# A change to a kernel

A Trainium2 kernel in raw Bass. Each change is traced through the code before it is run; then its result is given, and at the end why.

## The inputs

From the reference program:

~~~python
kernel_name = 'mk_xattn_ffn_d2_seqx_r4_f63f3b'
~~~

The reference program's inputs, by name, type and shape:

~~~text
x: float32 [32, 128, 256]
ctx_1024: float32 [32, 128, 256]
L0_xattn_Wq: float32 [256, 256]
L0_xattn_bq: float32 [256]
L0_xattn_Wk: float32 [256, 256]
L0_xattn_bk: float32 [256]
L0_xattn_Wv: float32 [256, 256]
L0_xattn_bv: float32 [256]
L0_xattn_Wo: float32 [256, 256]
L0_xattn_bo: float32 [256]
L0_ffn_w_freq_real: float32 [256, 256]
L0_ffn_w_freq_imag: float32 [256, 256]
L0_ffn_bias: float32 [256]
L1_xattn_w_qk: float32 [256, 512]
L1_xattn_b_qk: float32 [512]
L1_xattn_w_value: float32 [256, 256]
L1_xattn_b_value: float32 [256]
L1_xattn_w_off: float32 [256, 128]
L1_xattn_b_off: float32 [128]
L1_xattn_w_attw: float32 [256, 64]
L1_xattn_b_attw: float32 [64]
L1_xattn_w_out: float32 [256, 256]
L1_xattn_b_out: float32 [256]
L1_ffn_w_gate: float32 [768, 256]
L1_ffn_w_up: float32 [768, 256]
L1_ffn_w_down: float32 [256, 768]
~~~

## The kernel

This version passes the check below. Parts that the changes do not touch are left out, as marked.

~~~python
from contextlib import ExitStack
import numpy as np
import concourse.bass as bass
from concourse import mybir
F32 = mybir.dt.float32
BF16 = mybir.dt.bfloat16
I16 = mybir.dt.int16
U16 = mybir.dt.uint16
U32 = mybir.dt.uint32
ALU = mybir.AluOpType
ACT = mybir.ActivationFunctionType
AX = mybir.AxisListType
B, L, D = 32, 128, 256
# ... lines 14 to 17 left out
I = 768
IC = I // 128
WBLK = 32
QUAD = 4
NQ = B // QUAD
# ... lines 23 to 28 left out
PAIRS = NQ * TURN
# ... lines 30 to 47 left out
HALVES = 2 * NQ
NS = 11
UPS = 3 * NQ
# ... lines 51 to 120 left out
def by_quad(engine, step):
    for t in range(NQ):
        step(t, t % 2)
def before_last(t):
    return not isinstance(t, int) or t < NQ - 1
def at(b, n=1):
    return bass.ds(b, n) if not isinstance(b, int) else slice(b, b + n)
def build(nc, x, ctx_in, wq, wk, wv, wo, bq, bk, bv, bo, wfr, wfi, bf, wval, bval, woff, boff,
# ... lines 129 to 132 left out
    up_far = nc.dram_tensor("up_far", (128, NQ, IC, QUAD * L), F32, kind="Internal").ap()
    with ExitStack() as ctx:
        def sem(name):
            return ctx.enter_context(nc.semaphore(name))
        def sb(name, shape, dt=F32, scope=ctx):
            return scope.enter_context(nc.sbuf_tensor(name, shape, dt))
        pair = [ctx.enter_context(nc.psum_tensor(f"pair{i}", [128, 2, 512], F32)) for i in range(4)]
        bank = [pair[i // 2][:, i % 2, :] for i in range(8)]
        big = sb("big", [128, 7, 128])
        FWD, SAME, CROSS, MA, MB, INV, IDN = (big[:, i, :] for i in range(7))
        stats = sb("stats", [128, B, 6])
        lnt = sb("lnt", [128, 5, B])
        ends = sb("ends", [128, 2, B])
        rstd, nmr = sb("rstd", [128, B]), sb("nmr", [128, B])
        half = sb("half", [128, B])
        sampling = ExitStack()
        down_a = sb("down_a", [128, 2, QUAD * L], F32, sampling)
        sampling.close()
        xn = sb("xn", [128, 4, D])
# ... lines 152 to 157 stand in the diff
        upq_place = ExitStack()
        upq = sb("upq", [128, 4, IC, 256], I16, upq_place)
        upq_place.close()
        wgT = sb("wgT", [128, DC, I])
        wuT = sb("wuT", [128, DC, I])
        wdT = sb("wdT", [128, IC, D])
        x_sb = sb("x_sb", [128, B, D])
# ... lines 165 to 172 stand in the diff
        gq_place = ExitStack()
        gq = sb("gq", [128, 4, IC, 256], I16, gq_place)
        up_stage = sb("up_stage", [128, 3, 2, QUAD * L], F32, gq_place)
        gq_place.close()
        hid = sb("hid", [128, 4, IC, 128], F32, ffn)
        xn4 = sb("xn4", [128, 2, D], F32, ffn)
        ffn.close()
        small_f = sb("small_f", [3, 2, 128])
        small = sb("small", [3, 2, 128], BF16)
# ... lines 182 to 244 left out
        rows = sb("rows", [128, NQ, SLOTS, QUAD * L], BF16, ctx_place)
# ... lines 246 to 248 left out
        v63 = sb("v63", [QUAD * H, NQ, D], F32, lay1)
        w63T = sb("w63T", [QUAD * H, NQ, L], F32, lay1)
# ... lines 251 to 285 left out
        wtr_done, wcol_done, what_mm, what_done = sem("wtr_done"), sem("wcol_done"), sem("what_mm"), sem("what_done")
        pa_done, pb_done, inv_done, oT_copied = sem("pa_done"), sem("pb_done"), sem("inv_done"), sem("oT_copied")
        wo_done, x1_done = sem("wo_done"), sem("x1_done")
        xn2_ready, tr2_done, tr2_copied, mm2_done, x2_done = (
            sem("xn2_ready"), sem("tr2_done"), sem("tr2_copied"), sem("mm2_done"), sem("x2_done"))
        stored = sem("stored")
        load_g, deq_step, gw_turned, gw_kept = sem("load_g"), sem("deq_step"), sem("gw_turned"), sem("gw_kept")
        xn4_done, ends_done, xq_ready, xq_turned, xq_kept = (
            sem("xn4_done"), sem("ends_done"), sem("xq_ready"), sem("xq_turned"), sem("xq_kept"))
# ... lines 295 to 303 stand in the diff
        mm3_done, v_kept, off_kept = sem("mm3_done"), sem("v_kept"), sem("off_kept")
        v63_mm, v63_kept = sem("v63_mm"), sem("v63_kept")
        wstep, logit_ready, exp_done = sem("wstep"), sem("logit_ready"), sem("exp_done")
        ccx_ready, w63_ready = sem("ccx_ready"), sem("w63_ready")
        load_sel, sel_ready = sem("load_sel"), sem("sel_ready")
        parts_turned, w63_turned, hi_done, res_done, mid_done, lo_done, w63_kept = (
            sem("parts_turned"), sem("w63_turned"), sem("hi_done"), sem("res_done"), sem("mid_done"), sem("lo_done"), sem("w63_kept"))
        rows_kept = [sem("rows_kept_act"), sem("rows_kept_dve")]
        edge_ready, edge_used = sem("edge_ready"), sem("edge_used")
        down_mm, up_mm, down_done, hat_done, taken = (
            sem("down_mm"), sem("up_mm"), sem("down_done"), sem("hat_done"), sem("taken"))
        attT_copied, out_mm, x3_done, vz_clear, vz_ready = (
            sem("attT_copied"), sem("out_mm"), sem("x3_done"), sem("vz_clear"), sem("vz_ready"))
        parts_clear, summed = sem("parts_clear"), sem("summed")
        left_used = sem("left_used")
        def at_seq(b):
            return bass.ds(b * L, L) if not isinstance(b, int) else slice(b * L, (b + 1) * L)
        def at_tokens(t):
            return bass.ds(t * QUAD * L, QUAD * L) if not isinstance(t, int) else slice(t * QUAD * L, (t + 1) * QUAD * L)
# ... lines 323 to 329 stand in the diff
            engine.wait_ge(sig_done, h + 1)
# ... lines 331 to 337 stand in the diff
            return parts[:, g % 2, :, k * SIDES:(k + 1) * SIDES]
        def turned_parts(g):
            return parts[:, g % 2].rearrange("p (b n h) s -> p b n (h s)", b=SG, n=SLOTS)
        def tile_of(n, i):
            q, c, flip, pp, a = n // 16, n // 8 % 2, n // 4 % 2, n // 2 % 2, n % 2
            r = a ^ flip
            return q, c, r, pp, a, 2 * a + i, 32 * ((2 * i + r) % 4)
        def last_of_sum(k):
            return k // 2 * 4 + 2 + k % 2
# ... lines 347 to 352 left out
        def _(sp):
            def load(i):
                sp.dma_start(x_sb[:, i * XL:(i + 1) * XL, :], xr[:, i * XL:(i + 1) * XL, :]).then_inc(load_x[i], 16)
                sp.dma_start(c_sb[:, i * XL:(i + 1) * XL, :], cr[:, i * XL:(i + 1) * XL, :]).then_inc(load_ctx[i], 16)
            load(0)
            load(1)
            sp.wait_ge(bias_split, 4)
            for k in range(3):
                sp.dma_start(bias3[k:k + 1, :], bpart[:, k, :]).then_inc(bias_placed, 16)
            load(2)
            sp.dma_start(deq[:, 0].rearrange("p (c d) -> p c d", d=D), wgate.rearrange("(c p) d -> p c d", p=128)).then_inc(load_g, 16)
            sp.dma_start(deq[:, 1].rearrange("p (c d) -> p c d", d=D), wup.rearrange("(c p) d -> p c d", p=128)).then_inc(load_g, 16)
            sp.dma_start(deq[:, 2].rearrange("p (c d) -> p c d", d=I), wdown.rearrange("(c p) d -> p c d", p=128)).then_inc(load_g, 16)
            load(3)
            sp.dma_start(col[:], c_col).then_inc(load_l, 16)
            sp.dma_start(mask[:], c_mask).then_inc(load_l, 16)
            sp.dma_start(onat[:], woff.rearrange("(c p) n -> p c n", p=128)).then_inc(load_l, 16)
            sp.dma_start(wl1[:, :, 2 * HP:], watt.rearrange("(c p) n -> p c n", p=128)).then_inc(load_l, 16)
            sp.dma_start(wval_sb[:], wval.rearrange("(c p) n -> p c n", p=128)).then_inc(load_l, 16)
            sp.dma_start(wout_sb[:], wout.rearrange("(c p) n -> p c n", p=128)).then_inc(load_l, 16)
            for i in range(4, 8):
                load(i)
            sp.dma_start(fnat[:, 0], wfr.rearrange("(c p) n -> p c n", p=128)).then_inc(load_f, 16)
            sp.dma_start(fnat[:, 1], wfi.rearrange("(c p) n -> p c n", p=128)).then_inc(load_f, 16)
            sp.wait_ge(what_done, B // GRP)
            sp.dma_start(four[:], c_four).then_inc(load_f, 16)
            sp.wait_ge(gw_turned, 9)
            sp.dma_start(sel_f[:], c_sel).then_inc(load_sel, 16)
# ... lines 381 to 395 stand in the diff
                sp.dma_start(outr[:, i * 2:(i + 1) * 2, :], x_sb[:, i * 2:(i + 1) * 2, :]).then_inc(stored, 16)
            sp.wait_ge(stored, 16 * (B // 2))
        @block.gpsimd
        def _(pool):
            nc.gpsimd.memset(half[:], -0.5).then_inc(half_set, 1)
            def rstd_pow(n, part):
                p = LN_PARTS[n][part]
                pool.wait_ge(half_set, 3)
                pool.wait_ge(ln_step, 6 * (ln_before(n, part) + 1))
# ... lines 405 to 416 left out
            def product_b(b, s):
# ... lines 418 to 421 left out
                nc.gpsimd.tensor_tensor(
                    cross_sb[:, s, :].rearrange("p (h d) -> p h d", h=H),
                    vswap[:, s, :].rearrange("p (h d) -> p h d", h=H),
                    what[:, 1, at(b * H, H)].unsqueeze(2).broadcast_to([128, H, DH]),
                    ALU.mult).then_inc(pb_done, 1)
# ... lines 427 to 449 left out
            pool.wait_ge(v63_kept, NQ)
# ... lines 451 to 453 left out
            def part_heads(q, c):
                if q:
                    pool.wait_ge(taken, (q - 1) * 8 + c * 4 + 4)
                for r in range(2):
                    def heads(a):
                        return a[:, :, c * 128:(c + 1) * 128].rearrange("p b (m r d) -> p b m r d", r=2, d=DH)[:, :, :, r, :]
                    nc.gpsimd.tensor_copy(heads(vz[:, r]), heads(v_sb[:, at(q * QUAD, QUAD), :])).then_inc(vz_ready, 1)
            def edge(q):
                if q:
                    pool.wait_ge(edge_used, 2 * q)
                nc.gpsimd.tensor_tensor(v63m[:], v63[:, at(q), :].rearrange("p o d -> p (o d)"), mask[:, 0:D], ALU.mult).then_inc(edge_ready, 1)
                nc.gpsimd.tensor_tensor(w63m[:], w63T[:, at(q), :].broadcast_to([QUAD * H, QUAD, L]),
                                        mask[:, D:].unsqueeze(2).broadcast_to([QUAD * H, QUAD, L]), ALU.mult).then_inc(edge_ready, 1)
# ... lines 467 to 473 left out
            for q in range(NQ):
                for j in range(8):
# ... lines 476 to 479 left out
                    if j == 6 and q < NQ - 1:
                        part_heads(q + 1, 0)
                    if j == 7 and q < NQ - 1:
# ... lines 483 to 485 left out
            def widen(t, s, before=0):
                if before or late(t, 2):
                    pool.wait_ge(hid_mm, (before + t - 1) * IC)
                if not before:
                    pool.wait_ge(xq_kept, (t + 1) * QUAD)
                nc.gpsimd.tensor_copy(xqs[:, s], xqT[:, :, at_tokens(t)]).then_inc(xqs_ready, 1)
            for t in range(2):
                widen(t, t)
            for t in range(2, NQ):
# ... lines 495 to 505 stand in the diff
        @block.scalar
        def _(act):
            for i, src in enumerate((bq, bk, bv, bo, bf, bout, bval)):
                act.dma_start(brow[16 * i:16 * (i + 1), :], src.rearrange("(p n) -> p n", n=16)).then_inc(load_b, 16)
            for k in range(2):
                act.dma_start(brow[112 + 4 * k:116 + 4 * k, :], boff.rearrange("(p n k) -> k p n", k=2, n=16)[k],
                              allow_slow_non_contiguous=True).then_inc(load_b, 16)
            act.dma_start(brow[120:124, :], batt.rearrange("(p n) -> p n", n=16)).then_inc(load_b, 16)
            act.dma_start(big[:], c_big).then_inc(load_c, 16)
# ... lines 515 to 517 left out
            for i in range(4):
                act.wait_ge(wt_done, i + 1)
                nc.scalar.activation(wT[:, i], bank[i][:].rearrange("p (c o) -> p c o", c=DC), ACT.Copy).then_inc(wt_copied, 1)
            def copy_ft(b, s):
# ... lines 522 to 524 left out
                nc.scalar.activation(ft_sb[:, s].rearrange("p c t -> p (c t)"), bank[s][:], ACT.Copy).then_inc(ft_copied, 1)
            def copy_qv(b, s):
# ... lines 527 to 530 left out
                nc.scalar.activation(qq[:, s, 0, :], q, ACT.Copy)
                nc.scalar.activation(qq[0:64, s, 1, :], q[64:128], ACT.Copy)
                nc.scalar.activation(qq[64:128, s, 1, :], q[0:64], ACT.Copy).then_inc(q_copied, 1)
                nc.scalar.activation(vhat[:, at(b), :].rearrange("p o d -> p (o d)"), bank[4 + s][:, 0:D], ACT.Copy).then_inc(v_copied, 1)
            def roll_act(g, k):
# ... lines 536 to 538 left out
                if k == 1:
                    act.wait_ge(wtr_done, g + 1)
                    nc.scalar.activation(wcol[:, g * L:(g + 1) * L], bank[6][:, L:2 * L], ACT.Copy).then_inc(wcol_done, 1)
                if k == 2:
                    act.wait_ge(what_mm, g + 1)
                    nc.scalar.activation(what[:, :, g * L:(g + 1) * L], bank[7][:, 0:2 * L].rearrange("p (i n) -> p i n", i=2),
                                         ACT.Copy).then_inc(what_done, 1)
            def swap_v(b, s):
# ... lines 547 to 550 left out
                nc.scalar.activation(vswap[0:64, s, :], v[64:128], ACT.Copy)
                nc.scalar.activation(vswap[64:128, s, :], v[0:64], ACT.Copy).then_inc(v_swapped, 1)
            def keep_fold(i):
                act.wait_ge(fold_mm, i + 1)
                if i < 2:
                    nc.scalar.activation(pqT[:, i], bank[4 + i][:].rearrange("p (c o) -> p c o", c=DC), ACT.Copy).then_inc(fold_copied, 1)
                else:
                    nc.scalar.activation(fold[:], bank[6][:].rearrange("p (c o) -> p c o", c=DC), ACT.Copy).then_inc(fold_copied, 1)
            def keep_gw(i):
                act.wait_ge(gw_turned, i + 1)
                nc.scalar.activation((wgT, wuT, wdT)[i // 3][:].rearrange("p c o -> p (c o)")[:, (i % 3) * 512:(i % 3 + 1) * 512],
                                     bank[i % 2][:], ACT.Copy).then_inc(gw_kept, 1)
            def copy_oT(b, s):
# ... lines 564 to 566 left out
                nc.scalar.activation(oT[:, s].rearrange("p c t -> p (c t)"), bank[s][:, 0:D], ACT.Copy).then_inc(oT_copied, 1)
            def copy_tr2(b, s):
# ... lines 569 to 571 left out
                nc.scalar.activation(tr_sb[:, s].rearrange("p c t -> p (c t)"), bank[4 + s][:, 0:D], ACT.Copy).then_inc(tr2_copied, 1)
            def copy_tr3(b, s):
# ... lines 574 to 578 left out
                nc.scalar.activation(tr_sb[:, s].rearrange("p c t -> p (c t)"), bank[s][:, 0:D], ACT.Copy).then_inc(tr3_copied, 1)
                cT = bank[s][:, D:].rearrange("p (c t) -> p c t", c=DC)
                nc.scalar.activation(cdup[:, s].rearrange("p c (g j) -> p c g j", g=2),
                                     cT[:, :, JH:].unsqueeze(2).broadcast_to([128, DC, 2, JH]), ACT.Copy).then_inc(tr3_copied, 1)
                nc.scalar.activation(ctx63[:, :, at(b * H, H)], cT[:, :, JH - 1:JH].broadcast_to([128, DC, H]), ACT.Copy).then_inc(tr3_copied, 1)
            def keep_v(b, s):
                act.wait_ge(mm3_done, b + 1)
                nc.scalar.activation(v_sb[:, at(b), :].rearrange("p o d -> p (o d)"), bank[2 + s][:, 0:D], ACT.Copy).then_inc(v_kept, 1)
# ... lines 587 to 590 left out
                nc.scalar.activation(off[:, g % 2, j, :], bank[2 + s][:, D:D + 3 * HP], ACT.Copy).then_inc(off_kept, 1)
            def keep_w63():
                act.wait_ge(w63_turned, 1)
                for u in range(2):
                    nc.scalar.activation(w63T[:].rearrange("p (g u) t -> p g u t", u=2)[:, :, u, :],
                                         bank[0][u * QUAD * H:(u + 1) * QUAD * H, :].rearrange("p (g t) -> p g t", t=L), ACT.Copy).then_inc(w63_kept, 1)
# ... lines 597 to 599 left out
            def first_part(g):
# ... lines 601 to 603 left out
                nc.scalar.activation(part_rows(g, 0), ccx_rows(g), ACT.Copy).then_inc(hi_done, 1)
            def second_part(g):
                act.wait_ge(res_done, g + 1)
                nc.scalar.activation(part_rows(g, 1), ccx_rows(g), ACT.Copy).then_inc(mid_done, 1)
            def keep_rows(g):
                act.wait_ge(parts_turned, g + 1)
                for n in range(2):
                    nc.scalar.activation(rows[:, g, n, :], bank[4 + n], ACT.Copy).then_inc(rows_kept[0], 1)
            def keep_v63(p):
                act.wait_ge(v63_mm, p + 1)
                for u in range(2):
                    nc.scalar.activation(v63[:, 2 * p + u, :], bank[p % 2][u * QUAD * H:(u + 1) * QUAD * H, 0:D], ACT.Copy).then_inc(v63_kept, 1)
            for t in range(TICKS):
# ... lines 617 to 628 left out
                if t == S5:
                    act.wait_ge(load_sel, 16)
                    nc.scalar.activation(sel[:], sel_f[:], ACT.Copy).then_inc(sel_ready, 1)
# ... lines 632 to 655 left out
            def keep_attT(q, c):
# ... lines 657 to 659 left out
                nc.scalar.activation(attT[:, c, :], bank[4], ACT.Copy).then_inc(attT_copied, 1)
            for n in range(PAIRS):
                sample_act(n)
            keep_attT(NQ - 1, 1)
            def keep_xq(b, s):
                act.wait_ge(xq_turned, b + 1)
                nc.scalar.activation(xqT[:, :, at_seq(b)], bank[s][:, 0:D].rearrange("p (c t) -> p c t", c=DC),
                                     ACT.Copy, bias=-MAGIC).then_inc(xq_kept, 1)
            def keep_gate(t):
                for oc in range(IC):
                    act.wait_ge(hid_mm, t * IC + oc + 1)
                    nc.scalar.activation(wide[:, oc, at_tokens(t)], bank[2 + oc][:], ACT.Copy).then_inc(hid_kept, 1)
# ... lines 672 to 679 left out
            def keep_up(p):
                act.wait_ge(hid_mm, NQ * IC + 2 * p + 2)
                if p >= 3:
                    act.wait_ge(up_stored[p % 3], 16 * (p // 3))
                    act.wait_ge(up_peak, p - 2)
                nc.scalar.activation(up_stage[:, p % 3], pair[1 + p % 3][:], ACT.Copy).then_inc(up_kept, 1)
            def whole_gate(h):
                if h >= 4:
                    act.wait_ge(g2_done, h - 3)
# ... lines 689 to 698 stand in the diff
                if h + 1 < HALVES:
                    whole_gate(h + 1)
# ... lines 701 to 730 stand in the diff
                nc.scalar.activation(hid[:, 2 + s], wide[:, :, at_seq(b)], ACT.Identity, scale=unit[:, 4, 3:4], bias=unit[:, 7, 0:1]).then_inc(o_round, 1)
            act.wait_ge(unit_step, 1 + 5 * 5)
            staggered(act, B, [(0, round_o)])
        @block.tensor
        def _(pe):
            mm = nc.tensor.matmul
            pe.wait_ge(load_c, 32)
            pe.wait_ge(load_w, 16 * 4)
            for i in range(4):
                for oc in range(DC):
                    for dc in range(DC):
                        last = nc.tensor.transpose(bank[i][:, dc * D + oc * 128:dc * D + oc * 128 + 128],
                                                   wnat[:, i, oc, dc * 128:(dc + 1) * 128], IDN)
# ... lines 744 to 774 left out
            def roll_pe(g, k):
# ... lines 776 to 782 left out
                if k == 1:
                    pe.wait_ge(wrow_done, g + 1)
                    nc.tensor.transpose(bank[6][:, L:2 * L], wrow[:, g, :], IDN).then_inc(wtr_done, 1)
# ... lines 786 to 832 left out
            blocks = ([(w, c, oc, D) for w in range(2) for c in range(DC) for oc in range(IC)]
                      + [(2, ic, oc, I) for ic in range(IC) for oc in range(DC)])
            def turn_gw(i):
# ... lines 836 to 840 left out
                for k in range(4):
                    w, c, oc, width = blocks[i * 4 + k]
                    last = nc.tensor.transpose(bank[i % 2][:, k * 128:(k + 1) * 128],
                                               deq[:, w, oc * width + c * 128:oc * width + (c + 1) * 128], IDN)
                last.then_inc(gw_turned, 1)
            def turn2(b, s):
# ... lines 847 to 851 left out
                for c in range(DC):
                    last = nc.tensor.transpose(bank[4 + s][:, c * 128:(c + 1) * 128], xn[:, b % 4, c * 128:(c + 1) * 128], IDN)
# ... lines 854 to 862 left out
            def turn3(b, s):
# ... lines 864 to 868 left out
                for i, src in enumerate((xn[:, b % 4, :], c_sb[:, b, :])):
                    for c in range(DC):
                        last = nc.tensor.transpose(bank[s][:, i * D + c * 128:i * D + (c + 1) * 128],
                                                   src[:, c * 128:(c + 1) * 128], IDN)
# ... lines 873 to 913 left out
            def turn_w63():
                pe.wait_ge(w63_ready, NG)
                pe.wait_ge(v63_kept, NQ)
                for g in range(B // GRP):
                    last = nc.tensor.transpose(bank[0][:, g * 128:(g + 1) * 128], w63[:, g * 128:(g + 1) * 128], IDN)
                last.then_inc(w63_turned, 1)
            for t in range(TICKS):
# ... lines 921 to 943 left out
                if t == S5 + B + 1:
                    for p in range(NQ // 2):
# ... lines 946 to 977 left out
            def project_att(q, i, c):
                if c == 0:
# ... lines 980 to 982 left out
                    mm(bank[5][:].rearrange("p (b d) -> p b d", b=2), ones3,
                       bias3[:, BAT["bout"]:BAT["bout"] + D].unsqueeze(1).broadcast_to([3, 2, D]), start=True, stop=False)
# ... lines 985 to 989 left out
                elif i:
# ... lines 991 to 1014 left out
                sample_pe(n)
            take(SUMS - 2)
            take(SUMS - 1)
            for c in range(DC):
                project_att(NQ - 1, 0, c)
            for c in range(DC):
                project_att(NQ - 1, 1, c)
            pe.wait_ge(hat_done, PAIRS)
            keep_busy(24, bank[3])
            pe.wait_ge(attT_copied, 2 * NQ)
            def spread_peak(n):
                pe.wait_ge(peak_col, n + 1)
                nc.tensor.transpose(bank[0][:, 0:128], unit[:, n, 0:1].broadcast_to([128, 128]), IDN).then_inc(peak_spread, 1)
            spread_peak(0)
            def turn_xq(b, s):
                pe.wait_ge(xq_ready, b + 1)
                if late(b, 2):
                    pe.wait_ge(xq_kept, b - 1)
                for c in range(DC):
                    last = nc.tensor.transpose(bank[s][:, c * 128:(c + 1) * 128], xn[:, s, c * 128:(c + 1) * 128], IDN)
                last.then_inc(xq_turned, 1)
            def hidden(t, s):
                pe.wait_ge(xqs_ready, t + 1)
                for oc in range(IC):
                    if late(t, 1):
                        pe.wait_ge(hid_kept, (t - 1) * IC + oc + 1)
# ... lines 1041 to 1051 left out
            def up_pair(p):
                t, j = p // 3, p % 3
                if j == 0:
                    pe.wait_ge(xqs_ready, NQ + t + 1)
                if t:
                    pe.wait_ge(up_kept, p - 2)
                else:
                    pe.wait_ge(hid_kept, (NQ - 1) * IC + 2 * j + 2)
                for oc in (2 * j, 2 * j + 1):
                    for c in range(DC):
                        last = mm(bank[2 + oc], wuT[:, c, oc * 128:(oc + 1) * 128], xqs[:, t % 2, c, :], start=(c == 0), stop=(c == DC - 1))
                    last.then_inc(hid_mm, 1)
            for p in range(UPS):
# ... lines 1065 to 1072 stand in the diff
                    mm(bank[3], wdT[:, 0, 0:128], wdT[:].rearrange("p c o -> p (c o)")[:, 0:512], start=True, stop=True)
            def down_product(b, s):
                pe.wait_ge(o_whole, b + 1)
                if late(b, 2):
                    pe.wait_ge(y_done, b - 1)
                for ic in range(IC):
                    last = mm(bank[s][:, 0:D], hid[:, s, ic, :], wdT[:, ic, :], start=(ic == 0), stop=(ic == IC - 1))
                last.then_inc(down_out, 1)
            pe.wait_ge(up_kept, UPS)
            pe.wait_ge(o_peak, HALVES - 2)
            keep_wide(3)
            spread_peak(4)
# ... lines 1085 to 1087 left out
        def _(dve):
            V = nc.vector
            def moments(b, n):
                V.bn_stats(stats[:, at(b), :].rearrange("p o s -> p (o s)"), x_sb[:, at(b), :].rearrange("p o d -> p (o d)")).then_inc(bn_done[n], 1)
# ... lines 1092 to 1101 left out
            def ln_variance(n, part):
# ... lines 1103 to 1111 left out
                V.scalar_tensor_tensor(r3, r1, 0.25, r1, ALU.mult, ALU.mult).then_inc(ln_step, 1)
                dve.wait_ge(ln_step, k + 4)
                V.scalar_tensor_tensor(r2, r2, 1.0 / D, r3, ALU.mult, ALU.add).then_inc(ln_step, 1)
                dve.wait_ge(ln_step, k + 5)
                V.tensor_scalar(r4, r2, LN_EPS, None, ALU.add).then_inc(ln_step, 1)
            def ln_finish(n, part):
# ... lines 1118 to 1120 left out
                V.scalar_tensor_tensor(nmr[:, p], lnt[:, 0, p], -0.5, rstd[:, p], ALU.mult, ALU.mult).then_inc(ln_ready, 1)
                dve.wait_ge(ln_ready, ln_before(n, part) + 1)
            def normalise(b, s, ready):
                V.tensor_scalar(xn[:, b % 4, :], x_sb[:, at(b), :].rearrange("p o d -> p (o d)"), rstd[:, at(b)], nmr[:, at(b)],
                                ALU.mult, ALU.add).then_inc(ready, 1)
# ... lines 1126 to 1135 left out
            V.tensor_copy(idn16[:], IDN).then_inc(small_cast, 1)
            ln_finish(1, 0)
            def dequantise(b, s):
# ... lines 1139 to 1144 left out
                peaks, scale, inverse = (dsc[:, j, :] for j in range(3))
                def spread(a):
                    return a.unsqueeze(2).broadcast_to([128, DEQ // WBLK, WBLK])
                if s == 0:
# ... lines 1149 to 1151 left out
                    V.tensor_reduce(peaks, w, AX.X, ALU.max, apply_absolute_value=True).then_inc(deq_step, 1)
                    after(1)
                    V.tensor_scalar(scale, peaks, 1.0 / WMAX, 1e-12, ALU.mult, ALU.max).then_inc(deq_step, 1)
                    after(2)
                    V.reciprocal(inverse, scale).then_inc(deq_step, 1)
                    after(3)
                    V.tensor_tensor(w, w, spread(inverse), ALU.mult).then_inc(deq_step, 1)
                else:
# ... lines 1160 to 1164 left out
                    V.tensor_tensor(w, w, spread(scale), ALU.mult).then_inc(deq_step, 2)
# ... lines 1166 to 1169 left out
            def products(b, s):
# ... lines 1171 to 1174 left out
                V.tensor_tensor(ab[:, s], qq[:, s], k.unsqueeze(1).broadcast_to([128, 2, D]), ALU.mult).then_inc(prod_done, 1)
            def head_sums(b, s):
                dve.wait_ge(prod_done, b + 1)
                V.tensor_reduce(sab[:, :, at(b * H, H)], ab[:, s].rearrange("p a (h d) -> p a h d", h=H), AX.X, ALU.add).then_inc(sab_done, 1)
            def roll_dve(g, k):
                def after(n):
                    dve.wait_ge(top_step, g * 8 + n)
                if k == 0:
# ... lines 1183 to 1191 left out
                    V.tensor_tensor(w4[:, g, :], top8[:, g, 0:TOPK], top8[:, g, 0:1].broadcast_to([128, TOPK]), ALU.subtract).then_inc(d4_ready, 1)
                    after(3)
                    V.tensor_copy(idxf[:, g, :], idx8[:, g, 0:TOPK]).then_inc(top_step, 1)
                if k == 1:
                    dve.wait_ge(exp4_done, g + 1)
                    V.tensor_reduce(z4[:, 0, g:g + 1], w4[:, g, :], AX.X, ALU.add).then_inc(top_step, 1)
# ... lines 1198 to 1200 left out
                    V.tensor_tensor(w4[:, g, :], w4[:, g, :], z4[:, 1, g:g + 1].broadcast_to([128, TOPK]), ALU.mult).then_inc(top_step, 1)
# ... lines 1202 to 1204 left out
                    for i in range(TOPK):
                        last = V.tensor_scalar(hot[:, i, :], iota, idxf[:, g, i:i + 1], w4[:, g, i:i + 1], ALU.is_equal, ALU.mult)
                    last.then_inc(top_step, 1)
                if k == 2:
                    after(8)
                    V.tensor_reduce(wrow[:, g, :], hot[:].rearrange("p i t -> p t i"), AX.X, ALU.add).then_inc(wrow_done, 1)
            def product_a(b, s):
# ... lines 1212 to 1217 left out
                V.tensor_tensor(mix[:, b % 4, :].rearrange("p (h d) -> p h d", h=H),
                                vhat[:, at(b), :].rearrange("p o (h d) -> p (o h) d", h=H),
                                what[:, 0, at(b * H, H)].unsqueeze(2).broadcast_to([128, H, DH]),
                                ALU.mult).then_inc(pa_done, 1)
            def add_x(b, s, done, source, landed):
                dve.wait_ge(done, b + 1)
                xb = x_sb[:, at(b), :].rearrange("p o d -> p (o d)")
# ... lines 1225 to 1246 left out
            def sampling_weights(g, j):
# ... lines 1248 to 1250 left out
                def heads(a):
                    return a.rearrange("p (b h) -> p b h", b=SG).unsqueeze(3).broadcast_to([128, SG, H, NP])
# ... lines 1253 to 1259 left out
                if j == 1:
                    dve.wait_ge(off_kept, (g + 1) * SG)
                    after(0)
                    V.tensor_reduce(ts[:, 0, :].rearrange("p (b h) -> p b h", b=SG), att4, AX.X, ALU.max).then_inc(wstep, 1)
                    after(1)
                    V.tensor_tensor(point(te[:]), att4, heads(ts[:, 0, :]), ALU.subtract).then_inc(logit_ready, 1)
                if j == 2:
                    V.tensor_scalar(tx[:], offx, 0.0, 1.0, ALU.max, ALU.min).then_inc(wstep, 1)
                    after(2)
                    V.tensor_scalar(tx[:], tx[:], 1.0, L / 2.0, ALU.add, ALU.mult).then_inc(wstep, 1)
                    V.tensor_scalar(ty[:], offy, refy, 0.0, ALU.add, ALU.max).then_inc(wstep, 1)
                if j == 3:
                    after(3)
                    V.tensor_scalar(td[:], tx[:], -1.0, JH + 0.5, ALU.mult, ALU.add).then_inc(wstep, 1)
# ... lines 1274 to 1276 left out
                    V.tensor_reduce(ts[:, 1, :].rearrange("p (b h) -> p b h", b=SG), point(te[:]), AX.X, ALU.add).then_inc(wstep, 1)
                    after(7)
                    V.reciprocal(ts[:, 2, :], ts[:, 1, :]).then_inc(wstep, 1)
                if j == 4:
                    after(8)
                    V.scalar_tensor_tensor(point(te[:]), point(te[:]), -0.5, heads(ts[:, 2, :]), ALU.mult, ALU.mult).then_inc(wstep, 1)
# ... lines 1283 to 1285 left out
                    V.scalar_tensor_tensor(ccx[:, g % 2, :, 1, :], blocks(ty[:]), 3.0, blocks(te[:]), ALU.subtract, ALU.mult).then_inc(wstep, 1)
                    after(10)
                    V.scalar_tensor_tensor(ccx[:, g % 2, :, 0, :], blocks(tx[:]), 0.5, ccx[:, g % 2, :, 1, :], ALU.subtract, ALU.mult).then_inc(ccx_ready, 1)
                if j == 5:
                    V.scalar_tensor_tensor(blocks(tc[:]), blocks(td[:]), 0.0, ccx[:, g % 2, :, 1, :], ALU.max, ALU.mult).then_inc(wstep, 1)
                    after(11)
                    V.tensor_reduce(w63[:, at(g * SG * H, SG * H)].rearrange("p (b h) -> p b h", b=SG), point(tc[:]), AX.X, ALU.add).then_inc(w63_ready, 1)
# ... lines 1293 to 1296 left out
            for t in range(TICKS):
# ... lines 1298 to 1305 left out
                elif t < 22:
# ... lines 1307 to 1347 left out
            def add_out(q, i):
                dve.wait_ge(out_mm, 2 * q + i + 1)
                xb = x_sb[:, at(q * QUAD + 2 * i, 2), :]
# ... lines 1351 to 1355 left out
            def two_ends(q, i, k):
                dve.wait_ge(x3_done, 2 * q + i + 1)
                two = q * QUAD + 2 * i
                V.tensor_reduce(ends[:, k, at(two, 2)], x_sb[:, at(two, 2), :], AX.X, (ALU.max, ALU.min)[k]).then_inc(ends_done, 1)
            for n in range(PAIRS):
                sample_dve(n)
                if n == PAIRS - 2:
                    ln_variance(4, 0)
            for i in range(2):
                add_out(NQ - 1, i)
                two_moments(NQ - 1, i)
                for k in range(2):
                    two_ends(NQ - 1, i, k)
# ... lines 1369 to 1374 stand in the diff
            dve.wait_ge(ends_done, B)
            for k in range(2):
                V.tensor_tensor(lnt[:, k, :], ends[:, k, :], rstd[:], ALU.mult).then_inc(ends_done, 1)
            for k in range(2):
                dve.wait_ge(ends_done, B + 1 + k)
# ... lines 1380 to 1404 stand in the diff
                dve.wait_ge(unit_step, k + 5)
            dve.wait_ge(ends_done, B + 5)
            make_unit(0, 1)
            def norm4(b, s):
                if late(b, 2):
                    dve.wait_ge(xq_ready, b - 1)
                V.tensor_scalar(xn4[:, s, :], x_sb[:, at(b), :].rearrange("p o d -> p (o d)"), rstd[:, at(b)], nmr[:, at(b)],
                                ALU.mult, ALU.add).then_inc(xn4_done, 1)
            def quantise_x(b, s):
                dve.wait_ge(xn4_done, b + 1)
                if late(b, 2):
                    dve.wait_ge(xq_turned, b - 1)
# ... lines 1417 to 1423 stand in the diff
                        norm4(t * QUAD + k, k % 2)
                    if k:
                        quantise_x(t * QUAD + k - 1, (k - 1) % 2)
            def peak_quad(t, u):
                if before_last(t):
                    quantise_quad(t + 1)
                if late(t, 1):
                    peak_gate(t - 1)
# ... lines 1432 to 1467 stand in the diff
                V.tensor_tensor(gate_half(h), upq[:, h % 4], g2q[:, h % 4], ALU.mult).then_inc(o_done, 1)
            def peak_product(h):
                dve.wait_ge(o_done, h + 1)
                V.tensor_reduce(peak[:, 4, h:h + 1], gate_half(h), AX.XY, ALU.max, apply_absolute_value=True).then_inc(o_peak, 1)
            for h in range(HALVES + 1):
                if h < HALVES:
                    hidden_product(h)
                if h:
                    peak_product(h - 1)
            dve.wait_ge(o_peak, HALVES)
            make_unit(4, HALVES)
# ... lines 1479 to 1483 left out
            def add_y(b, s):
                dve.wait_ge(down_out, b + 1)
                xb = x_sb[:, at(b), :].rearrange("p o d -> p (o d)")
                V.scalar_tensor_tensor(xb, bank[s][:, 0:D], unit[:, 4, 2:3], xb, ALU.mult, ALU.add).then_inc(y_done, 1)
# ... lines 1488 to 1504 left out
~~~

## The check

Each version is built for the chip and then run in the instruction-level simulator with its race detector on. The run must end, and the outputs must be finite and agree with the reference within bounds. A version can fail by a data race, a semaphore race, a deadlock, NaN or inf, wrong values, a read of memory that it has not written, or a refusal by the build. The simulator fills memory that was never written with NaN and refuses most reads of bytes that still belong to an earlier tile.

## Change 1, to the kernel above

~~~diff
--- before.py
+++ after.py
@@ -152,6 +152,7 @@
         tr_sb = sb("tr_sb", [128, 2, DC, 128])
         peak = sb("peak", [128, 5, 64])
         unit = sb("unit", [128, 8, 8])
+        top_i, top_f, top_u = sb("top_i", [128, 2], I16), sb("top_f", [128, 1]), sb("top_u", [128, 2], U16)
         sq_place = ExitStack()
         sq = sb("sq", [128, 2, IC, 256], U16, sq_place)
         sq_place.close()
@@ -165,8 +166,8 @@
         ffn = ExitStack()
         wide = sb("wide", [128, IC, B * L], F32, ffn)
         up_place = ExitStack()
+        g2q = sb("g2q", [128, 4, IC, 256], I16, up_place)
         ups = sb("ups", [128, 3, IC, QUAD * L], F32, up_place)
-        g2q = sb("g2q", [128, 4, IC, 256], I16, up_place)
         up_place.close()
         xqT = sb("xqT", [128, DC, B * L], I16, ffn)
         xqs = sb("xqs", [128, 2, DC, QUAD * L], F32, ffn)
@@ -295,9 +296,10 @@
         peak_col, peak_spread, peak_all, unit_step = sem("peak_col"), sem("peak_spread"), sem("peak_all"), sem("unit_step")
         xqs_ready, hid_mm, hid_kept, hid_peak = sem("xqs_ready"), sem("hid_mm"), sem("hid_kept"), sem("hid_peak")
         up_peak, up_kept = sem("up_peak"), sem("up_kept")
+        top_found, top_whole, top_sig, top_gated = sem("top_found"), sem("top_whole"), sem("top_sig"), sem("top_gated")
         up_stored, up_back = [sem(f"up_stored{i}") for i in range(3)], [sem(f"up_back{i}") for i in range(3)]
-        gate_whole, sig_done, sig_whole, g2_done, g2_peak = (
-            sem("gate_whole"), sem("sig_done"), [sem(f"sig_whole_{e}") for e in ("act", "dve", "pool")], sem("g2_done"), sem("g2_peak"))
+        gate_whole, sig_done, sig_whole, g2_done = (
+            sem("gate_whole"), sem("sig_done"), [sem(f"sig_whole_{e}") for e in ("dve", "pool")], sem("g2_done"))
         up_whole, g2_whole, o_done, o_peak = sem("up_whole"), sem("g2_whole"), sem("o_done"), sem("o_peak")
         o_round, o_whole, down_out, y_done = sem("o_round"), sem("o_whole"), sem("down_out"), sem("y_done")
         xn3_ready, tr3_done, tr3_copied = sem("xn3_ready"), sem("tr3_done"), sem("tr3_copied")
@@ -323,7 +325,7 @@
         def gate_half(h):
             return wide[:, :, h * 256:(h + 1) * 256]
         def sig_engine(h):
-            return (0, 1, 0, 2)[h % 4]
+            return (0, 1, 0, 0)[h % 4]
         def sig_nth(h):
             return sum(sig_engine(i) == sig_engine(h) for i in range(h + 1))
         def sig_free(engine, h):
@@ -331,7 +333,9 @@
             if h >= 2:
                 engine.wait_ge(g2_done, h - 1)
         def ups_before(h):
-            return range(3 * h // 2, 3 * (h + 1) // 2)
+            return range((UPS - 3) * h // HALVES, (UPS - 3) * (h + 1) // HALVES)
+        def up_slot(t):
+            return (1, 0, 2)[t % 3]
         def ccx_rows(g):
             return ccx[:, g % 2].rearrange("p n k t -> p n (k t)")
         def part_rows(g, k):
@@ -381,15 +385,20 @@
             for p in range(UPS):
                 sp.wait_ge(up_kept, p + 1)
                 sp.dma_start(up_far[:, p // 3, 2 * (p % 3):2 * (p % 3) + 2, :], up_stage[:, p % 3]).then_inc(up_stored[p % 3], 16)
+                if p == UPS - 4:
+                    for j in range(3):
+                        sp.wait_ge(up_stored[j], 16)
+                    sp.wait_ge(g2_done, HALVES)
+                    sp.dma_start(ups[:, up_slot(0)], up_far[:, 0]).then_inc(up_back[0], 16)
             sp.wait_ge(hid_mm, 2 * NQ * IC)
-            for t in range(NQ):
+            for t in range(1, NQ):
                 for j in range(3):
-                    sp.wait_ge(up_stored[j], 16 * (t + 1))
+                    sp.wait_ge(up_stored[j], 16 * (NQ if t == 2 else t + 1))
                 if t == 2:
-                    sp.wait_ge(g2_done, HALVES)
+                    sp.wait_ge(up_peak, UPS)
                 if t >= 3:
                     sp.wait_ge(up_whole, 2 * (t - 2))
-                sp.dma_start(ups[:, t % 3], up_far[:, t]).then_inc(up_back[t % 3], 16)
+                sp.dma_start(ups[:, up_slot(t)], up_far[:, t]).then_inc(up_back[t % 3], 16)
             sp.wait_ge(x3_done, 2 * NQ)
             for i in range(B // 2):
                 sp.wait_ge(y_done, (i + 1) * 2)
@@ -495,11 +504,11 @@
                 widen(t, t % 2)
             def whole_sigmoid(h):
                 sig_free(pool, h)
-                nc.gpsimd.tensor_scalar(sq[:, h % 2], gate_half(h), 65536.0, None, ALU.mult).then_inc(sig_whole[2], 1)
+                nc.gpsimd.tensor_scalar(sq[:, h % 2], gate_half(h), 65536.0, None, ALU.mult).then_inc(sig_whole[1], 1)
             for t in range(2):
                 widen(t, t, NQ)
             for h in range(HALVES):
-                if sig_engine(h) == 2:
+                if sig_engine(h) == 1:
                     whole_sigmoid(h)
                 if h % 2 == 1 and h // 2 + 2 < NQ:
                     widen(h // 2 + 2, h // 2 % 2, NQ)
@@ -689,10 +698,16 @@
                 nc.scalar.activation(gq[:, h % 4], gate_half(h), ACT.Copy, scale=unit[:, 1, 3:4]).then_inc(gate_whole, 1)
             def sigmoid(h):
                 act.wait_ge(gate_whole, h + 1)
+                if h == HALVES - 2:
+                    act.wait_ge(hid_peak, 2 * NQ + 1)
                 nc.scalar.activation(gate_half(h), gq[:, h % 4], ACT.Sigmoid, scale=unit[:, 1, 2:3]).then_inc(sig_done, 1)
-            def whole_sigmoid(h):
-                sig_free(act, h)
-                nc.scalar.activation(sq[:, h % 2], gate_half(h), ACT.Copy, scale=65536.0).then_inc(sig_whole[0], 1)
+            def top_sigmoid():
+                act.wait_ge(top_found, 1)
+                nc.scalar.activation(top_i[:, 0:1], peak[:, 1, 2 * NQ:2 * NQ + 1], ACT.Copy, scale=unit[:, 1, 3:4]).then_inc(top_whole, 1)
+                act.wait_ge(top_whole, 1)
+                nc.scalar.activation(top_f[:], top_i[:, 0:1], ACT.Sigmoid, scale=unit[:, 1, 2:3]).then_inc(top_sig, 1)
+                act.wait_ge(top_sig, 1)
+                nc.scalar.activation(top_u[:, 0:1], top_f[:], ACT.Copy, scale=65536.0).then_inc(top_sig, 1)
             act.wait_ge(unit_step, 1 + 2 * 5)
             whole_gate(0)
             for h in range(HALVES):
@@ -701,30 +716,30 @@
                 sigmoid(h)
                 for p in ups_before(h):
                     keep_up(p)
-                if sig_engine(h) == 0:
-                    whole_sigmoid(h)
+                if h == 4:
+                    top_sigmoid()
+            for p in range(UPS - 3, UPS):
+                keep_up(p)
             def whole_up(h):
                 t = h // 2
                 if h % 2 == 0:
                     act.wait_ge(up_back[t % 3], 16 * (t // 3 + 1))
                 if h >= 4:
                     act.wait_ge(o_done, h - 3)
-                nc.scalar.activation(upq[:, h % 4], ups[:, t % 3, :, h % 2 * 256:(h % 2 + 1) * 256], ACT.Copy, scale=unit[:, 2, 3:4]).then_inc(up_whole, 1)
+                nc.scalar.activation(upq[:, h % 4], ups[:, up_slot(t), :, h % 2 * 256:(h % 2 + 1) * 256], ACT.Copy, scale=unit[:, 2, 3:4]).then_inc(up_whole, 1)
             def whole_g2(h):
                 if h >= 4:
                     act.wait_ge(o_done, h - 3)
                 nc.scalar.activation(g2q[:, h % 4], gate_half(h), ACT.Copy, scale=unit[:, 3, 3:4]).then_inc(g2_whole, 1)
             act.wait_ge(unit_step, 1 + 3 * 5)
-            act.wait_ge(g2_done, HALVES)
-            whole_up(0)
-            whole_up(1)
-            for j in range(3):
-                act.wait_ge(up_stored[j], 16 * NQ)
+            act.wait_ge(xqs_ready, 2 * NQ)
+            whole_g2(0)
+            whole_g2(1)
             act.wait_ge(unit_step, 1 + 4 * 5)
             for h in range(HALVES):
-                whole_g2(h)
+                whole_up(h)
                 if h + 2 < HALVES:
-                    whole_up(h + 2)
+                    whole_g2(h + 2)
             def round_o(b, s):
                 if late(b, 2):
                     act.wait_ge(o_whole, b - 1)
@@ -1065,8 +1080,9 @@
                 if p == 2:
                     pe.wait_ge(xq_kept, B)
                     spread_peak(1)
+                if p == UPS - 1:
+                    spread_peak(2)
                 up_pair(p)
-            spread_peak(2)
             spread_peak(3)
             def keep_wide(n):
                 for _ in range(n):
@@ -1369,6 +1385,7 @@
             ln_variance(4, 1)
             for part in range(2):
                 ln_finish(4, part)
+            V.memset(peak[:, 1, NQ - 1:NQ], 0.0).then_inc(hid_peak, 1)
             V.memset(unit[:, 5:8, :], 1.0).then_inc(unit_step, 1)
             dve.wait_ge(unit_step, 1)
             V.memset(unit[:, 7, 0:1], MAGIC)
@@ -1380,25 +1397,34 @@
                 V.tensor_tensor(ends[:, k, :], lnt[:, k, :], nmr[:], ALU.add).then_inc(ends_done, 1)
             dve.wait_ge(ends_done, B + 4)
             V.tensor_reduce(peak[:, 0, 0:1], ends[:], AX.XY, ALU.max, apply_absolute_value=True).then_inc(ends_done, 1)
-            def make_unit(n, count):
-                V.tensor_reduce(unit[:, n, 0:1], peak[:, n, 0:count], AX.X, ALU.max).then_inc(peak_col, 1)
-                dve.wait_ge(peak_spread, n + 1)
+            def peak_up(p):
+                dve.wait_ge(up_kept, p + 1)
+                V.tensor_reduce(peak[:, 2, p:p + 1], up_stage[:, p % 3], AX.XY, ALU.max, apply_absolute_value=True).then_inc(up_peak, 1)
+            def make_unit(n, count, between=()):
+                seq = (0, 1, 3, 2, 4)[n]
+                V.tensor_reduce(unit[:, n, 0:1], peak[:, n, 0:count], AX.X, ALU.max, apply_absolute_value=True).then_inc(peak_col, 1)
+                for p in between:
+                    peak_up(p)
+                dve.wait_ge(peak_spread, seq + 1)
                 V.tensor_reduce(unit[:, n, 1:2], bank[0][:, 0:128], AX.X, ALU.max).then_inc(peak_all, 1)
-                dve.wait_ge(peak_all, n + 1)
+                dve.wait_ge(peak_all, seq + 1)
                 raw = unit[:, 5, n:n + 1]
-                k = n * 5 + 1
+                k = seq * 5 + 1
                 V.tensor_tensor(unit[:, n, 4:5], unit[:, n, 1:2], raw, ALU.mult).then_inc(unit_step, 1)
                 dve.wait_ge(unit_step, k + 1)
                 V.tensor_scalar(unit[:, n, 2:3], unit[:, n, 4:5], 1.0 / QMAX, 1e-12, ALU.mult, ALU.max).then_inc(unit_step, 1)
                 dve.wait_ge(unit_step, k + 2)
                 V.reciprocal(unit[:, n, 5:6], unit[:, n, 2:3]).then_inc(unit_step, 1)
                 dve.wait_ge(unit_step, k + 3)
-                V.tensor_tensor(unit[:, n, 3:4], unit[:, n, 5:6], raw, ALU.mult).then_inc(unit_step, 1)
+                if n == 3:
+                    V.scalar_tensor_tensor(unit[:, n, 3:4], unit[:, n, 5:6], -1.0, raw, ALU.mult, ALU.mult).then_inc(unit_step, 1)
+                else:
+                    V.tensor_tensor(unit[:, n, 3:4], unit[:, n, 5:6], raw, ALU.mult).then_inc(unit_step, 1)
                 if n == 0:
                     V.tensor_copy(unit[:, 5, 1:3], unit[:, 0, 2:3].broadcast_to([128, 2])).then_inc(unit_step, 1)
                 elif n == 1:
                     V.tensor_scalar(unit[:, 5, 3:4], unit[:, 1, 2:3], 1.0 / 65536, None, ALU.mult).then_inc(unit_step, 1)
-                elif n == 3:
+                elif n == 2:
                     V.tensor_tensor(unit[:, 5, 4:5], unit[:, 3, 2:3], unit[:, 2, 2:3], ALU.mult).then_inc(unit_step, 1)
                 else:
                     V.tensor_copy(unit[:, 6, n:n + 1], unit[:, n, 2:3]).then_inc(unit_step, 1)
@@ -1417,7 +1443,11 @@
                 V.tensor_scalar(xn[:, s, :], xn4[:, s, :], unit[:, 0, 3:4], MAGIC, ALU.mult, ALU.add).then_inc(xq_ready, 1)
             def peak_gate(t):
                 dve.wait_ge(hid_kept, (t + 1) * IC)
-                V.tensor_reduce(peak[:, 1, at(t)], wide[:, :, at_tokens(t)], AX.XY, ALU.max, apply_absolute_value=True).then_inc(hid_peak, 1)
+                if t == NQ - 1:
+                    V.tensor_reduce(peak[:, 1, NQ + t:NQ + t + 1], wide[:, :, at_tokens(t)], AX.XY, ALU.max, apply_absolute_value=True).then_inc(hid_peak, 1)
+                else:
+                    V.tensor_reduce(peak[:, 1, t:t + 1], wide[:, :, at_tokens(t)], AX.XY, ALU.max).then_inc(hid_peak, 1)
+                    V.tensor_reduce(peak[:, 1, NQ + t:NQ + t + 1], wide[:, :, at_tokens(t)], AX.XY, ALU.min).then_inc(hid_peak, 1)
             def quantise_quad(t):
                 for k in range(QUAD + 1):
                     if k < QUAD:
@@ -1432,36 +1462,37 @@
             quantise_quad(0)
             by_quad(dve, peak_quad)
             peak_gate(NQ - 1)
-            dve.wait_ge(hid_peak, NQ)
-            make_unit(1, NQ)
-            def peak_up(p):
-                dve.wait_ge(up_kept, p + 1)
-                V.tensor_reduce(peak[:, 2, p:p + 1], up_stage[:, p % 3], AX.XY, ALU.max, apply_absolute_value=True).then_inc(up_peak, 1)
+            dve.wait_ge(hid_peak, 2 * NQ)
+            make_unit(1, 2 * NQ)
+            V.tensor_reduce(peak[:, 1, NQ - 1:NQ], wide[:, :, at_tokens(NQ - 1)], AX.XY, ALU.max).then_inc(hid_peak, 1)
+            dve.wait_ge(hid_peak, 2 * NQ + 1)
+            V.tensor_reduce(peak[:, 1, 2 * NQ:2 * NQ + 1], peak[:, 1, 0:NQ], AX.X, ALU.max).then_inc(top_found, 1)
             def whole_sigmoid(h):
                 sig_free(dve, h)
-                V.tensor_scalar(sq[:, h % 2], gate_half(h), 65536.0, None, ALU.mult).then_inc(sig_whole[1], 1)
+                V.tensor_scalar(sq[:, h % 2], gate_half(h), 65536.0, None, ALU.mult).then_inc(sig_whole[0], 1)
             def gated(h):
                 dve.wait_ge(sig_whole[sig_engine(h)], sig_nth(h))
-                V.tensor_tensor(gate_half(h), sq[:, h % 2], gq[:, h % 4], ALU.mult).then_inc(g2_done, 1)
-            def peak_gated(h):
-                dve.wait_ge(g2_done, h + 1)
-                V.tensor_reduce(peak[:, 3, h:h + 1], gate_half(h), AX.XY, ALU.max, apply_absolute_value=True).then_inc(g2_peak, 1)
+                V.tensor_tensor_reduce(gate_half(h), sq[:, h % 2], gq[:, h % 4], -1.0, -3.0e38, ALU.mult, ALU.max,
+                                       accum_out=peak[:, 3, h:h + 1]).then_inc(g2_done, 1)
+            def top_product():
+                dve.wait_ge(top_sig, 2)
+                V.tensor_tensor(peak[:, 3, HALVES:HALVES + 1], top_u[:, 0:1], top_i[:, 0:1], ALU.mult).then_inc(top_gated, 1)
             for h in range(HALVES):
                 for p in ups_before(h):
                     peak_up(p)
-                if sig_engine(h) == 1:
+                if sig_engine(h) == 0:
                     whole_sigmoid(h)
                 if h:
                     gated(h - 1)
-                if h >= 2:
-                    peak_gated(h - 2)
+                if h == 8:
+                    top_product()
             gated(HALVES - 1)
+            dve.wait_ge(top_gated, 1)
+            dve.wait_ge(g2_done, HALVES)
+            make_unit(3, HALVES + 1, (UPS - 3, UPS - 2))
+            peak_up(UPS - 1)
             dve.wait_ge(up_peak, UPS)
             make_unit(2, UPS)
-            peak_gated(HALVES - 2)
-            peak_gated(HALVES - 1)
-            dve.wait_ge(g2_peak, HALVES)
-            make_unit(3, HALVES)
             def hidden_product(h):
                 dve.wait_ge(up_whole, h + 1)
                 dve.wait_ge(g2_whole, h + 1)
~~~

### Trace

**Step 1. The hunks, in order.**
- `top_i` I16 [128,2], `top_f` F32 [128,1] and `top_u` U16 [128,2] are added after `unit`.
- `g2q` and `ups` swap order inside `up_place`.
- Semaphores `top_found, top_whole, top_sig, top_gated` are added. `g2_peak` goes, and `sig_whole` shrinks to (dve, pool).
- `sig_engine` becomes (0,1,0,0). `ups_before` now spreads 21 pairs over 16 halves. `up_slot` is (1,0,2).
- SP loads `up_far[:, 0]` early, at p = 20. The later loads start at t = 1 with changed waits.
- Pool uses `sig_whole[1]`.
- ACT gains `top_sigmoid` and a `hid_peak` wait, loses `whole_sigmoid`, and exchanges the order of `whole_up` and `whole_g2`.
- PE issues `spread_peak(2)` before `up_pair(23)`.
- DVE gets a memset of `peak[:, 1, 7:8]`, a reordered `make_unit` with `seq`, split max/min gate peaks, a fused `tensor_tensor_reduce`, `top_product`, and `make_unit(3)` ahead of `make_unit(2)`.

**Step 2. Overlay after `wide`.** Byte offsets per partition: `xqT` 0–16384, `xqs` 16384–24576, `gq` 24576–36864, `up_stage` 36864–49152. The new `g2q` is 0–12288; `ups` slots start at 12288, 24576 and 36864. The end is still 49152, so the swap costs no space.
- Load t=0 goes to slot 1, the bytes of `gq`. Is `gq` still read? `sp.wait_ge(g2_done, HALVES)` comes after all 16 `gated` reads, each of which followed its sigmoid.
- Load t=1 goes to slot 0, over the `xqT` tail and `xqs`. `hid_mm` 96 means every matmul on `xqs` has finished, and those needed every widen.
- Load t=2 goes to slot 2, over `up_stage`. `up_stored` at 16*8 and `up_peak` at 24 cover its readers.
- t=3 returns to slot 1 after `up_whole` 2, the two reads of t=0.
- `g2q` lies over `xqT`, and `act.wait_ge(xqs_ready, 2 * NQ)` follows the last widen. The layout holds.

**Step 3. Can SP at p = 20 stall the kernel?** It waits for `g2_done` 16 before storing p = 21..23. `ups_before(0)` = {0}, `ups_before(8)` = {10}, `ups_before(15)` = {19,20}. DVE reaches `gated(15)` having needed `up_kept` 21 at most. `keep_up(21)` needs `up_stored[0]` 112, supplied by p = 18, and `up_peak` 19; `keep_up(23)` needs `up_peak` 21, met at h = 15. No cycle appears through SP.

**Step 4. Pool and ACT progress.** `widen(7)` at h = 11 needs `hid_mm` 84, hence `up_pair(17)`, hence `up_kept` 15, which `keep_up(14)` gives at ACT's h = 11. `whole_gate(h+1)` needs `g2_done` h-2, which DVE supplies in its iteration h-2. Pool's sigmoids are h = 1, 5, 9, 13, and `sig_nth` counts 1 to 4. These waits can all be met.

**Step 5. Gate peaks.** `hid_peak` counts the memset (1), two for each of t = 0..6 (14) and one for t = 7: 16, matching `2 * NQ`. The late max of quad 7 raises it to 17, and ACT's `sigmoid(14)` waits for 17 before overwriting that quad; `sigmoid(15)` follows on ACT's FIFO queue. `peak[:, 1, 0:16]` is fully written when it is reduced, so the column that t = 7 leaves alone is covered by the memset.

**Step 6. The top value.** ACT waits on `top_found`, then `top_whole`, then `top_sig` 1; DVE waits on `top_sig` 2. DVE at h = 8 has already needed `sig_done` 9, past ACT's h = 4. Each one-column buffer has a writer before its reader.

**Step 7. Sign.** `gated` writes -(sq*gq) and accumulates the maximum of that; `top_product` supplies the positive end, and the absolute reduction takes the larger. `unit[:, 3, 3:4]` carries -1.0, so `g2q` regains its sign. Whether `tensor_tensor_reduce` applies its scale before the accumulator, the Trainium skill does not say.

**Step 8. `unit_step` under `seq`.** `make_unit(3)` has seq 2, k = 11, and ends at 16, which is ACT's `1 + 3 * 5`. `make_unit(2)` has seq 3 and ends at 21, ACT's `1 + 4 * 5`. The `n == 2` branch multiplies two values that are by then both made. The counts agree.

**Step 9. The peak broadcast: which column does PE read?** DVE's third call is `make_unit(3, HALVES + 1, ...)`. It writes `unit[:, 3, 0:1]` and raises `peak_col` to 3. PE's third call is `spread_peak(2)`. Its definition lies outside every hunk:
`pe.wait_ge(peak_col, n + 1)`
`nc.tensor.transpose(bank[0][:, 0:128], unit[:, n, 0:1].broadcast_to([128, 128]), IDN)`.
With n = 2 the wait is met at 3, but the source is `unit[:, 2, 0:1]`. `seq` was given to DVE's waits only.

Who has written `unit[:, 2, 0:1]` by then? `V.memset(unit[:, 5:8, :], 1.0)` covers rows 5 to 7. `make_unit(0)` and `make_unit(1)` write rows 0, 1 and 5, and `make_unit(1)` no part of row 2. The only printed writer is `make_unit(2)`, and DVE reaches it after `make_unit(3)` has waited on `peak_spread` 3, which this very transpose increments. The read therefore always precedes the write, and no race can make it come out right.

**Step 10. Could older data lie there?** `sampling` closes after `down_a`, 4096 bytes, and `xn` takes 4 * 256 * 4 = 4096 bytes at that place. `unit` comes after `tr_sb`, so no printed earlier tile covers it. The bytes are the simulator's unwritten fill.

**Step 11. Consequence.** The transpose spreads that fill into `bank[0]`, DVE reduces it into `unit[:, 3, 1:2]`, and the g2 scale follows from it. Afterwards `spread_peak(3)` would read row 3 for `make_unit(2)`, a finite but wrong peak for `up`. The first harm is the unwritten read.

**Step 12. Weighing.** Layout, waits and counts of the other parts close. The unchanged row index in `spread_peak` against the swapped calls is certain on every schedule: PE should read never-written `unit[:, 2, 0:1]`. The alternative label is NaN on the way, since the fill is NaN; the cause and the first event are the read itself. Forecast: the run fails there.

Verdict before the run: it reads memory that it has not written, or goes out of bounds (chance of passing: 4 in 100).

### Result

The version produced NaN or inf.

~~~text
NonfiniteError: pair0 has 16384 nan elements, 100%
~~~

## Trying a fix

Step 9 found this fault. The 16384 NaN elements in `pair0` are the 128 by 128 output of `spread_peak(2)` in `bank[0]`, all of it, transposed from never-written `unit[:, 2, 0:1]`. The repair tried here gives PE's third and fourth calls rows 3 and 2, leaving the `peak_col` waits alone.

~~~diff
--- before.py
+++ after.py
@@ -1040,5 +1040,6 @@
             def spread_peak(n):
                 pe.wait_ge(peak_col, n + 1)
-                nc.tensor.transpose(bank[0][:, 0:128], unit[:, n, 0:1].broadcast_to([128, 128]), IDN).then_inc(peak_spread, 1)
+                row = (0, 1, 3, 2, 4)[n]
+                nc.tensor.transpose(bank[0][:, 0:128], unit[:, row, 0:1].broadcast_to([128, 128]), IDN).then_inc(peak_spread, 1)
             spread_peak(0)
             def turn_xq(b, s):
~~~

The third transpose now reads row 3, written before `peak_col` reaches 3, and the fourth reads row 2 before `peak_col` reaches 4. Calls 0, 1 and 4 keep their rows, and no count or space changes. What remains is what the NaN hid: the scale and accumulator behaviour of `tensor_tensor_reduce`, the reused `ups` bytes and the early load. Their waits close on recount, so passing is likely. Chance of passing: 85 in 100.

The patched version passed the check.

The run confirms that giving the third and fourth spreads rows 3 and 2 is enough in the simulator; the patched version was not run on a chip. One clause of the try is false as written, "the fourth reads row 2 before `peak_col` reaches 4": row 2 is written before `peak_col` reaches 4, and the fourth transpose, which waits for 4, reads it after that. The patch cures the fault: it adds no wait and gives up no overlap and no part of the change. No other printed place needs the same mend. No run tested the fused `tensor_tensor_reduce`, the early load or the `ups` layout alone, so none is proven by itself.

## Why change 1 failed

The deciding rule comes from the code: a semaphore count says how many writes happened, not which row of `unit` was written. In the kernel before the change the calls on both engines ran 0, 1, 2, 3, 4, so call number and row agreed, and the count also vouched for the row.

A chip would be harmed too (not run): by the code, `make_unit(3)` would take its peak from whatever bytes lie in row 2.

The trace in hindsight. The cause was right, but the kind of failure was not. Step 9 decided it.

Step 12 is false in its forecast that the run fails at the read, and in the kind that its verdict names: the run let the read go and stopped on NaN in PSUM, the label that step 12 set second. That the read comes first and is the cause, as steps 11 and 12 say, is right; it was not what the check reported.

The counts in steps 2 to 5 and step 8 hold when recounted. Step 10 rested on printed tiles only, with allocations left out; the NaN fits its unwritten bytes. Step 7's doubt about scale before accumulation is not settled by the failing run, which had run all 16 of those instructions (`make_unit(3)` follows `g2_done` 16) but stopped before any output was compared. The patched version leaves that instruction unchanged and passes in the simulator.

To carry over. When a change reorders calls whose producer and consumer share only a counting semaphore, check that the consumer's row index follows the new order as well as its count. Where a read of never-written bytes is let through, as the transpose's was, work out the fill: here NaN reached PSUM and was reported there.
